# A change to a kernel

A Trainium2 kernel in raw Bass. Each change is traced through the code before it is run; then its result is given, and at the end why.

## The inputs

From the reference program:

~~~python
kernel_name = 'mk_adaln_d2_jaxref_r8_0b6299'
~~~

The reference program's inputs, by name, type and shape:

~~~text
L0_attn_x: float32 [2, 1024, 256]
L0_attn_Wq: float32 [256, 256]
L0_attn_bq: float32 [256]
L0_attn_Wk: float32 [256, 256]
L0_attn_bk: float32 [256]
L0_attn_Wv: float32 [256, 256]
L0_attn_bv: float32 [256]
L0_attn_Wo: float32 [256, 256]
L0_attn_bo: float32 [256]
L0_ffn_Wg: float32 [256, 8]
L0_ffn_w1: float32 [8, 256, 896]
L0_ffn_w3: float32 [8, 256, 896]
L0_ffn_w2: float32 [8, 896, 256]
L0_c: float32 [2, 256]
L0_wmod: float32 [256, 1536]
L1_attn_Wq: float32 [256, 256]
L1_attn_Wk: float32 [256, 256]
L1_attn_Wv: float32 [256, 256]
L1_attn_Wo: float32 [256, 256]
L1_attn_gamma: float32 [16]
L1_attn_beta: float32 [16]
L1_ffn_gate_w: float32 [4, 16, 256]
L1_ffn_expert_w: float32 [4, 16, 256, 256]
L1_c: float32 [2, 256]
L1_wmod: float32 [256, 1536]
~~~

## The kernel

This version passes the check below. Parts that the changes do not touch are left out, as marked.

~~~python
from contextlib import ExitStack
import concourse.bass as bass
from concourse import mybir
F32 = mybir.dt.float32
F32R = mybir.dt.float32r
BF16 = mybir.dt.bfloat16
U32 = mybir.dt.uint32
I32 = mybir.dt.int32
ALU = mybir.AluOpType
ACT = mybir.ActivationFunctionType
AX_X = mybir.AxisListType.X
P = 128
D = 256
KC = D // P
B = 2
S = 1024
TB = S // P
T = B * TB
HN = 16
HD = D // HN
# ... lines 21 to 24 left out
SLOT = 256
SLOTS = (T * P * 2 + E0 * (SLOT - 1)) // SLOT
E1 = 16
L1N = 4
PAIRS = E1 // 2
STK = 64
# ... lines 31 to 34 left out
C_ID, C_TRI, C_ONE, C_COS, C_SIN = 0, 128, 256, 384, 512
C_THR, C_SLOT, C_SC, C_BE, C_MQ, C_W = 640, 648, 672, 673, 801, 929
class Tally:
    def __init__(self, sem):
        self.sem, self.n, self.at = sem, 0, {}
    def plan(self, label, k=1):
        self.n += k
        self.at[label] = self.n
    def wait(self, eng, label):
        eng.wait_ge(self.sem, self.at[label])
def adaln_kernel(nc, x, cT0, wmod0, wqkv0, bqkv0, wo0, bo0, wg, w1, w3, w2,
                 cT1, wmod1, wqkv1, wo1, gamma, beta, gw1, ew1, consts, out):
    ctx = ExitStack()
    with ctx:
        def sem(name):
            return ctx.enter_context(nc.semaphore(name))
        def tally(name):
            return Tally(sem(name))
        def sb(name, shape, dt, scope=ctx):
            return scope.enter_context(nc.sbuf_tensor(name, shape, dt))
        PS = ctx.enter_context(nc.psum_tensor("PS", [P, 8, 512], F32))
# ... lines 56 to 58 left out
        X = sb("X", [P, T, D], F32)
        CST = sb("CST", [P, C_W], F32)
        IDB = sb("IDB", [P, P], BF16)
        MQB = sb("MQB", [P, P], BF16)
        BE = sb("BE", [P, P], F32R)
        CS = sb("CS", [P, 2, KC, B], F32)
        CB = sb("CB", [P, KC, B, P], F32)
        MOD = sb("MOD", [P, B, 3 * D], F32)
        STAT = sb("STAT", [P, T, 6], F32)
        MV = sb("MV", [P, T, 2], F32)
        SM = sb("SM", [P, 6, T], F32)
# ... lines 70 to 72 left out
        Q = sb("Q", [P, HN // 2, S], F32R, sa)
        K = [sb("KA", [P, HN // 2, S], F32R, sa), sb("KB", [P, HN // 2, S], F32R, sa)]
        V = sb("V", [P, TB, HN, HD + 1], F32, sa)
# ... lines 76 to 84 left out
        OT = sb("OT", [P, S], F32, sa)
        ON = sb("ON", [P, TB, D], F32, sa)
# ... lines 87 to 100 left out
        HR = [flat[:, 6144 + 256 * g:6400 + 256 * g] for g in range(2)]
# ... lines 102 to 110 left out
        WG = sb("WG", [P, KC, E0], F32, sf)
        HF = sb("HF", [P, T, D], F32, sf)
        W01 = sb("W01", [P, 2, T], F32, sf)
        IX = sb("IX", [P, 2, T], U32, sf)
        HG = sb("HG", [P, 2, KC, P], F32, sf)
# ... lines 116 to 137 left out
        XT = sb("XT", [P, 2, 2, D], F32, sf)
# ... lines 139 to 148 left out
        HH = sb("HH", [P, HC, SLOT], F32R, sf)
# ... lines 150 to 160 left out
        HR1 = sb("HR1", [P, 2, D], F32, sg)
        XH = sb("XH", [P, KC, T * P], F32R, sg)
        XL = sb("XL", [P, KC, T * P], F32R, sg)
        AC = sb("AC", [P, 2, T, D], F32, sg)
# ... lines 165 to 167 left out
        LT = sb("LT", [E1, T * P], F32, sg)
# ... lines 169 to 171 left out
        EX = sb("EX", [P, T, E1], F32, sg)
# ... lines 173 to 176 left out
        ER = sb("ER", [P, 2, KC, 2, D], F32, sg)
        EH = sb("EH", [P, 2, KC, 2, D], F32R, sg)
        EL = sb("EL", [P, 2, KC, 2, D], F32R, sg)
        OUT_T = sb("OUT_T", [P, 2, D], F32, sg)
        sg.close()
        USES = [("A", 0, 0), ("A", 0, 1), ("F", 0), ("A", 1, 0), ("A", 1, 1), ("F", 1)]
# ... lines 183 to 194 left out
        mod_ready = tally("mod_ready")
# ... lines 196 to 198 left out
        w_ready = tally("w_ready")
        sq_in = tally("sq_in")
        sq_out = tally("sq_out")
        fm_sq = tally("fm_sq")
# ... lines 203 to 208 stand in the diff
        ht_lo = tally("ht_lo")
        qkv_done = tally("qkv_done")
        q_ready = tally("q_ready")
        v_ready = tally("v_ready")
# ... lines 213 to 269 left out
        gw_hi = sem("gw_hi")
        gw_lo = sem("gw_lo")
        gt_mm = tally("gt_mm")
        gt_evac = tally("gt_evac")
        gt_tr = tally("gt_tr")
# ... lines 275 to 281 stand in the diff
        ex_mm = sem("ex_mm")
        wp_ready = sem("wp_ready")
        ev_a = sem("ev_a")
        ev_b = sem("ev_b")
        ln_tr = tally("ln_tr")
# ... lines 287 to 290 left out
        for n in range(4):
            mod_w.plan(n, 16)
            mod_mm.plan(n, B)
            mod_ready.plan((n, "rows"), 2 * B)
            for b in range(B):
                mod_ready.plan((n, b))
        for L in range(2):
# ... lines 298 to 300 left out
        for u in USES:
            if u[2:] != (1,):
                for what in (sq_in, sq_out, stats_ready):
                    what.plan(u[:2])
            for t in range(T if u[0] == "F" else TB):
# ... lines 306 to 311 stand in the diff
                    ht_lo.plan((u, t))
        for L, b in UNITS:
            if (L, b) == (0, 0):
                for what in ("ones", "KA", "KB"):
                    stage_init.plan((L, what))
# ... lines 317 to 388 left out
        for L, b in UNITS:
# ... lines 390 to 444 left out
            if (L, b) == (0, 1):
                for t in range(T):
                    x_new.plan(("F", 0, t))
        for l in range(L1N):
# ... lines 449 to 451 left out
            for t in range(T if l < L1N - 1 else 0):
                ln_tr.plan((l, t))
                ln_hi.plan((l, t))
                ln_lo.plan((l, t))
        def between(first):
            slots = [[] for _ in range(2 * T + 2)]
            after = 10 if first else T
            for t in range(T):
                if not first:
                    slots[t] += [("product", t), ("evac0", t)]
                    slots[t + 1].append(("evac1", t))
                else:
                    slots[t].insert(0, ("hat", t))
                    slots[t + 1].append(("normalise", t))
# ... lines 466 to 469 left out
            for c in range(4):
                slots[4 * c + 7] += [("gate", c), ("evac", c)]
                slots[4 * c + 8] += [("gate_rows", c), ("top", c), ("exp", c)]
                slots[4 * c + 9].append(("weights", c))
            return [x for slot in slots for x in slot]
        def run_between(l, parts):
            for what, x in between(l is None):
                if l == L1N - 1 and what not in ("product", "evac0", "evac1"):
# ... lines 478 to 495 stand in the diff
            def __call__(self, ins):
                self.n += 1
                ins.then_inc(self.sem, 1)
                self.eng.wait_ge(self.sem, self.n)
        block = ctx.enter_context(nc.Block())
        @block.sync
        def _(sp):
# ... lines 503 to 507 left out
            def attention_loads(L):
                wm, w, wo = (wmod0, wqkv0, wo0) if L == 0 else (wmod1, wqkv1, wo1)
                sp.dma_start(wmraw, wm[:, 0:3 * D].rearrange("(k p) n -> p k n", p=P)).then_inc(mod_w.sem, 16)
                if L == 0:
                    sp.dma_start(X[:, :, :], x.rearrange("(t p) d -> p t d", p=P)).then_inc(x_load, 16)
# ... lines 513 to 582 left out
            for l in range(L1N):
# ... lines 584 to 586 left out
            for par in range(2):
                for k in range(KC):
                    sp.dma_start(ER[:, par, k, :, :], ew_pairs[par, k]).then_inc(er_load[par], 16)
            with sp.Fori(0, L1N * PAIRS // 2 - 1, 1) as i:
                for par in range(2):
                    sp.wait_ge(er_lo, i * 2 + (par + 1))
                    for k in range(KC):
                        sp.dma_start(ER[:, par, k, :, :],
# ... lines 595 to 597 left out
                sp.wait_ge(o_ready, t + 1)
                sp.dma_start(out[t * P:(t + 1) * P, :], OUT_T[:, t % 2, :]).then_inc(stored[t % 2], 16)
            for par in range(2):
                sp.wait_ge(stored[par], 16 * T // 2)
# ... lines 602 to 607 stand in the diff
                        pool.wait_ge(dn_mm, SLOTS + 2)
                    pool.memset(V[:, :, :, HD:HD + 1], 1.0).then_inc(stage_init.sem, 1)
                    if L == 0:
                        stage_init.wait(pool, (L, "ones"))
                        pool.memset(K[0][STK:P, :, :].bitcast(F32), 0.0).then_inc(stage_init.sem, 1)
                        stage_init.wait(pool, (L, "KA"))
                        pool.memset(K[1][0:STK, :, :].bitcast(F32), 0.0).then_inc(stage_init.sem, 1)
                        stage_init.wait(pool, (L, "KB"))
                else:
# ... lines 617 to 623 stand in the diff
                for g in range(2):
                    pool.memset(QS[g][:, :, MH:STK], 0.0).then_inc(stage_init.sem, 1)
                    pool.memset(KS[g][:, :, MH:MH + 2], 1.0).then_inc(stage_init.sem, 1)
                    pool.memset(KS[g][:, :, MH + 2:STK], 0.0).then_inc(stage_init.sem, 1)
            def project(L, b):
# ... lines 629 to 635 stand in the diff
                        src = TQ[t % 2].rearrange("p (a h c) -> p a h c", a=2, h=HN)
                        pool.tensor_tensor(QS[t % 2][:, :, 2 * HD:3 * HD].bitcast(F32R), src[:, 0, :, :], QS[t % 2][:, :, 0:HD],
                                           ALU.subtract).then_inc(stage_lo.sem, 1)
                        pool.tensor_tensor(KS[t % 2][:, :, HD:2 * HD].bitcast(F32R), src[:, 1, :, :], KS[t % 2][:, :, 0:HD],
                                           ALU.subtract).then_inc(stage_lo.sem, 1)
            def mask(L, b):
# ... lines 642 to 650 left out
                for t in range(TB):
                    gated.wait(pool, (L, b, t))
                    tile = X[:, b * TB + t, :]
                    pool.tensor_tensor(tile, tile, GT2[:, t % 2, :], ALU.add).then_inc(x_new.sem, 1)
# ... lines 655 to 660 stand in the diff
                for c in range(2):
                    pool.indirect_dma_start(slot_in[:, :], bass.IndirectOffsetOnAxis(ap=IX[:, c, t:t + 1], axis=0),
                                            HF[:, t, :], None).then_inc(scattered, 16)
            def low_slot_weights(s, par):
                pool.wait_ge(dn_mm, s + 1)
                for n in (1, 2):
                    for h, (raw, hi, lo) in enumerate(split_steps(n, par)):
                        pool.wait_ge(ws_hi[n], s * 2 + (h + 1))
                        pool.tensor_tensor(lo, raw, hi.bitcast(F32), ALU.subtract).then_inc(ws_lo[n], 1)
            with pool.Fori(0, (SLOTS - 1) // 2, 1) as i:
# ... lines 671 to 681 left out
                                            ).then_inc(gathered[t % 2], 16)
            for b in range(B):
                project(1, b)
                mask(1, b)
# ... lines 686 to 695 stand in the diff
                        pool.wait_ge(er_hi, n + 1)
                        pool.wait_ge(ex_mm, n * T + T)
                        pool.tensor_tensor(EL[:, par, :, :, :], ER[:, par, :, :, :],
                                           EH[:, par, :, :, :].bitcast(F32), ALU.subtract).then_inc(er_lo, 1)
        @block.scalar
        def _(act):
            act.wait_ge(loaded, 48)
            act.activation(CS[:, :, :, :], CS[:, :, :, :], ACT.Silu).then_inc(silu_c, 1)
            def high_weights(L):
                w_load.wait(act, L)
                if L == 1:
# ... lines 707 to 712 left out
            def root(use):
                sq_in.wait(act, use)
                act.activation(SM[:, 1, :], SM[:, 0, :], ACT.Sqrt).then_inc(sq_out.sem, 1)
            def hat(use, t, h):
                if t >= 2 and use == ("F", 1):
                    tr_done.wait(act, (use, t - 2))
                act.activation(h, X[:, t, :], ACT.Identity, bias=SM[:, 4, t:t + 1],
                               scale=SM[:, 2, t:t + 1]).then_inc(x_hat.sem, 1)
            def transposed_hi(use, t):
                tr_done.wait(act, (use, t))
                if use == ("F", 0):
# ... lines 724 to 726 left out
                elif use == ("F", 1):
                    dst = XH[:, :, t * P:(t + 1) * P]
                else:
                    if t >= 2:
                        qkv_done.wait(act, use[1:] + (t - 2,))
                    dst = HTH[:, t % 2, :, :]
                act.activation(dst, tile_transposed(use, t).rearrange("p (k c) -> p k c", k=KC),
# ... lines 734 to 810 left out
            stats_ready.wait(act, ("F", 0))
# ... lines 812 to 854 left out
            for t in range(T):
# ... lines 856 to 861 left out
                rows = (slice(STK, P), slice(0, STK))[t % 2]
# ... lines 863 to 867 left out
            act.wait_ge(gw_load, 16 * L1N)
            act.activation(GWH[:, :, :, :], GR[:, :, :, :], ACT.Copy).then_inc(gw_hi, 1)
            def high_pair(n, par, count):
                act.wait_ge(er_load[par], count)
                act.wait_ge(ex_mm, n * T + T)
                act.activation(EH[:, par, :, :, :], ER[:, par, :, :, :], ACT.Copy).then_inc(er_hi, 1)
# ... lines 874 to 878 left out
            def gate_exp_(l, c):
                gt_max.wait(act, (l, c))
                tiles = EX[:, 4 * c:4 * c + 4, :]
                act.activation(tiles, tiles, ACT.Exp).then_inc(gt_exp.sem, 1)
            def layer_input_hi(l, t):
                ln_tr.wait(act, (l, t))
# ... lines 885 to 888 left out
            stats_ready.wait(act, ("F", 1))
# ... lines 890 to 902 left out
        def _(dve):
# ... lines 904 to 922 left out
            def modulation_rows(n):
                mod_mm.wait(dve, n)
                for b in range(B):
                    src = modulation_of(b)
                    dve.tensor_copy(MOD[:, b, 0:D], src[:, 0:D]).then_inc(mod_ready.sem, 1)
                    dve.tensor_scalar(MOD[:, b, D:2 * D], src[:, D:2 * D], 1.0, None, ALU.add).then_inc(mod_ready.sem, 1)
                mod_ready.wait(dve, (n, "rows"))
            def modulation_gate(n):
                for b in range(B):
# ... lines 932 to 936 left out
                    dve.scalar_tensor_tensor(out=MOD[:, b, 2 * D:3 * D], in0=GT2[:, 1, :], scalar=-1.0,
                                             in1=GT2[:, 0, :], op0=ALU.add, op1=ALU.mult).then_inc(mod_ready.sem, 1)
                    mod_ready.wait(dve, (n, b))
            def fold_feature_map():
                w_load.wait(dve, 1)
                heads = {k: wraw[:, k, 0:2 * D].rearrange("p (h c) -> p h c", c=HD) for k in range(KC)}
                for k in range(KC):
                    link(dve.tensor_tensor(heads[k], heads[k], GB[:, 0, None, :].to_broadcast([P, 2 * HN, HD]), ALU.mult))
                    link(dve.tensor_reduce(FS[:, k, :], heads[k], AX_X, ALU.add))
                    dve.scalar_tensor_tensor(out=heads[k], in0=FS[:, k, :, None].to_broadcast([P, 2 * HN, HD]), scalar=-1.0 / HD,
                                             in1=heads[k], op0=ALU.mult, op1=ALU.add).then_inc(w_folded, 1)
                dve.memset(BZ[:, :].bitcast(F32), 0.0)
                dve.memset(braw[0:2, 2 * D:3 * D], 0.0)
                link(dve.tensor_reduce(FS[:, KC, 0:1], GB[:, 1, :], AX_X, ALU.add))
                link(dve.tensor_scalar(FS[:, KC, 1:2], FS[:, KC, 0:1], -1.0 / HD, None, ALU.mult))
                dve.tensor_scalar(braw[0:2, 0:2 * D].rearrange("p (h c) -> p h c", c=HD),
                                  GB[0:2, 1, None, :].to_broadcast([2, 2 * HN, HD]), FS[0:2, KC, 1:2], None,
                                  ALU.add).then_inc(w_folded, 1)
            def low_weights(L):
                w_hi.wait(dve, L)
                dve.tensor_tensor(WL[:, :, :], wraw, WH[:, :, :].bitcast(F32), ALU.subtract).then_inc(w_ready.sem, 1)
                dve.tensor_tensor(WOL[:, :, :], woraw, WOH[:, :, :].bitcast(F32), ALU.subtract).then_inc(w_ready.sem, 1)
                for dst, raw in ((BZ, braw), (BOZ, boraw))[:2 - L]:
                    dve.scalar_tensor_tensor(out=dst[0:2, :], in0=dst[0:2, :].bitcast(F32), scalar=CST[0:2, C_SC:C_SC + 1],
                                             in1=raw[0:2, :], op0=ALU.mult, op1=ALU.add).then_inc(w_ready.sem, 1)
            def refine(y, v, tmp):
                link(dve.tensor_tensor(tmp, y, y, ALU.mult))
                link(dve.tensor_tensor(tmp, tmp, v, ALU.mult))
                link(dve.tensor_scalar(tmp, tmp, -0.5, 1.5, ALU.mult, ALU.add))
                link(dve.tensor_tensor(y, y, tmp, ALU.mult))
            def tile_statistics(t):
                link(dve.bn_stats(STAT[:, t, :], X[:, t, :]))
                link(dve.bn_aggr(MV[:, t, :], STAT[:, t, :]))
            def statistics(use):
                dve.tensor_scalar(SM[:, 0, :], MV[:, :, 1], LN_EPS, None, ALU.add).then_inc(sq_in.sem, 1)
                sq_out.wait(dve, use)
                link(dve.reciprocal(SM[:, 2, :], SM[:, 1, :]))
                refine(SM[:, 2, :], SM[:, 0, :], SM[:, 3, :])
# ... lines 975 to 980 stand in the diff
                          else (HTH[:, t % 2, :, :], HTL[:, t % 2, :, :]))
                dve.tensor_tensor(lo, tile_transposed(use, t).rearrange("p (k c) -> p k c", k=KC), hi.bitcast(F32),
                                  ALU.subtract).then_inc(ht_lo.sem, 1)
            def rotate(b, t):
# ... lines 985 to 990 left out
                dve.tensor_tensor(TA.rearrange("p (h c) -> p h c", c=HD), src,
                                  cos[:, None, :].to_broadcast([P, 2 * HN, HD]), ALU.mult)
                tb = TB_.rearrange("p (h c) -> p h c", c=HD)
                for o in range(2):
                    last = dve.tensor_tensor(tb[:, :, o:HD:2], src[:, :, 1 - o:HD:2],
                                             sin[:, None, o:HD:2].to_broadcast([P, 2 * HN, HD // 2]), ALU.mult)
                link(last)
                dve.tensor_tensor(TQ[t % 2], TA, TB_, ALU.add).then_inc(q_ready.sem, 1)
            def feature_map(b, t):
                fm_sq.wait(dve, (b, t))
                link(dve.tensor_reduce(FS[:, 3, :], SQ[t % 2].rearrange("p (h c) -> p h c", c=HD), AX_X, ALU.add))
                dve.tensor_scalar(FS[:, 0, :], FS[:, 3, :], 1.0 / HD, LN_EPS, ALU.mult, ALU.add).then_inc(fm_in.sem, 1)
# ... lines 1003 to 1005 left out
                link(dve.tensor_scalar(FS[:, 4, 0:HN], FS[:, 4, 0:HN], 0.25, None, ALU.mult))
                dve.tensor_tensor(TQ[t % 2].rearrange("p (h c) -> p h c", c=HD),
                                  PS[:, 2 + t % 2, :].rearrange("p (h c) -> p h c", c=HD),
                                  FS[:, 4, :, None].to_broadcast([P, 2 * HN, HD]), ALU.mult).then_inc(q_ready.sem, 1)
# ... lines 1010 to 1016 left out
            def project(L, b):
                use = ("A", L, b)
# ... lines 1019 to 1036 left out
            def attend(L, b):
                last_max = (L, b, "max", 0, TB - 1, 3, 1)
                for st in STEPS[L]:
# ... lines 1040 to 1042 left out
                    elif st[0] == "msc":
# ... lines 1044 to 1048 left out
                        dve.tensor_tensor(MS[:, :, 1, :].bitcast(F32R), MX[:, 1, :, :], MS[:, :, 0, :],
                                          ALU.subtract).then_inc(ms_ready.sem, 1)
# ... lines 1051 to 1057 left out
                    if st[0] == "st" and on_vector(L, st):
# ... lines 1059 to 1067 left out
                        dve.tensor_tensor(dst, src, dst, ALU.mult).then_inc(p_dve.sem, 1)
                    if st[0] == "otr":
# ... lines 1070 to 1080 left out
                        dve.tensor_tensor(ON[:, 4 * half:4 * half + 4, 64 * g:64 * g + 64].rearrange("p t (j c) -> p t j c", j=4),
                                          src[:, :, :, 0:HD], rc[:, :, :, None].to_broadcast([P, 4, 4, HD]),
                                          ALU.mult).then_inc(on_ready.sem, 1)
                for t in range(TB + 3):
                    if t < TB:
                        ont_hi.wait(dve, (L, b, t))
                        dve.tensor_tensor(HTL[:, t % 2, :, :],
                                          PS[:, bank[(L, b, "ont", t)], 0:D].rearrange("p (k c) -> p k c", k=KC),
                                          HTH[:, t % 2, :, :].bitcast(F32), ALU.subtract).then_inc(ont.sem, 1)
                    if 1 <= t <= TB:
                        pr_done.wait(dve, (L, b, t - 1))
                        if t >= 3:
                            x_new.wait(dve, ("A", L, b, t - 3))
                        dve.tensor_tensor(GT2[:, (t - 1) % 2, :], PS[:, (t - 1) % 2, 0:D], MOD[:, b, 2 * D:3 * D],
                                          ALU.mult).then_inc(gated.sem, 1)
                    if b == 1 and t >= 3:
                        x_new.wait(dve, ("A", L, b, t - 3))
# ... lines 1098 to 1100 left out
            for t in range(T):
                last = dve.bn_stats(STAT[:, t, :], X[:, t, :])
# ... lines 1103 to 1107 left out
            statistics(("A", 0))
# ... lines 1109 to 1115 left out
            dve.memset(R2[:, :, :], BIG)
            link(dve.memset(PRE[:, :, :], 0.0))
            link(dve.memset(OF[:, :], 0.0))
            modulation_rows(1)
# ... lines 1120 to 1126 stand in the diff
            for t in range(T):
                last = dve.max(T8[:, t, :], LG[:, t, 0:E0])
            link(last)
            dve.tensor_copy(R2[:, :, 0:2], T8[:, :, 0:2])
            dve.tensor_copy(R1[:, :, 0:1], T8[:, :, 0:1])
            link(dve.tensor_tensor(WT[:, 1, :], T8[:, :, 1], T8[:, :, 0], ALU.subtract))
# ... lines 1133 to 1140 left out
            link(dve.tensor_tensor(A1[:, :, :], MM[:, :, :], A0[:, :, :], ALU.subtract))
            dve.wait_ge(gate_exp, 1)
            link(dve.tensor_scalar(WT[:, 1, :], WT[:, 0, :], 1.0, None, ALU.add))
            link(dve.reciprocal(W01[:, 0, :], WT[:, 1, :]))
            link(dve.tensor_tensor(W01[:, 1, :], W01[:, 0, :], WT[:, 0, :], ALU.mult))
# ... lines 1146 to 1148 left out
            for t in range(T):
                link(dve.tensor_tensor(PRE[:, t + 1, :], PRE[:, t, :], TOT[:, t, :], ALU.add))
            link(dve.tensor_tensor(CMP[:, :, :], PRE[:, T, :, None].to_broadcast([P, E0, 8]),
                                   CST[:, None, C_THR:C_THR + 8].to_broadcast([P, E0, 8]), ALU.is_gt))
            link(dve.tensor_reduce(NT[:, :], CMP[:, :, :], AX_X, ALU.add))
            for e in range(E0):
                link(dve.tensor_tensor(OF[:, e + 1:e + 2], OF[:, e:e + 1], NT[:, e:e + 1], ALU.add))
            link(dve.tensor_tensor(POS[:, :, :], WIN[:, :, :], PRE[:, 0:T, :], ALU.add))
# ... lines 1157 to 1168 left out
            def low_slot_weights(s, par, h):
                dve.wait_ge(ws_hi[0], s * 2 + (h + 1))
                raw, hi, lo = split_steps(0, par)[h]
                dve.tensor_tensor(lo, raw, hi.bitcast(F32), ALU.subtract).then_inc(ws_lo[0], 1)
            def low_slot_rows(s, par):
                dve.wait_ge(xs_hi, s + 1)
                dve.tensor_tensor(XTL[:, par, :, :], PS[:, 6, :].rearrange("p (k c) -> p k c", k=KC),
                                  XTH[:, par, :, :].bitcast(F32), ALU.subtract).then_inc(xs_lo, 1)
            def hidden_gate(s, c):
# ... lines 1178 to 1180 left out
                dve.tensor_tensor(GG[:, c % 3, :], PS[:, c % 4, SLOT:2 * SLOT], SI[:, c % 2, :], ALU.mult).then_inc(up_gate, 1)
            def hidden_low(s, c):
                dve.wait_ge(up_hi, s * HC + (c + 1))
                dve.tensor_tensor(HL[:, c, :], GG[:, c % 3, :], HH[:, c, :].bitcast(F32), ALU.subtract).then_inc(up_lo, 1)
# ... lines 1185 to 1213 left out
            for t in range(T):
                dve.wait_ge(gathered[t % 2], 32 * (t // 2 + 1))
                dve.wait_ge(g_first, t + 1)
                if t >= 2:
                    x_new.wait(dve, ("F", 0, t - 2))
                dve.scalar_tensor_tensor(out=GT2[:, 1, :], in0=G0[:, t % 2, 1, :], scalar=W01[:, 1, t:t + 1], in1=GT[:, t % 2, :],
                                         op0=ALU.mult, op1=ALU.add).then_inc(g_used, 1)
                dve.wait_ge(g_used, t + 1)
                link(dve.tensor_tensor(GT2[:, 0, :], GT2[:, 1, :], MOD[:, t // TB, 2 * D:3 * D], ALU.mult))
                dve.tensor_tensor(X[:, t, :], X[:, t, :], GT2[:, 0, :], ALU.add).then_inc(x_new.sem, 1)
                x_new.wait(dve, ("F", 0, t))
# ... lines 1225 to 1231 left out
            statistics(("A", 1))
# ... lines 1233 to 1237 left out
            statistics(("F", 1))
            modulation_gate(3)
            def gate_top(l, c):
                gt_tr.wait(dve, (l, c))
                tiles = slice(4 * c, 4 * c + 4)
                dve.tensor_copy(LGT[:, tiles, :], PS[:, 7, 0:4 * E1].rearrange("p (t e) -> p t e", t=4)).then_inc(gt_read.sem, 1)
# ... lines 1244 to 1247 left out
                dve.tensor_tensor(EX[:, tiles, :], LGT[:, tiles, :], M8[:, tiles, 0:1].to_broadcast([P, 4, E1]),
                                  ALU.subtract).then_inc(gt_max.sem, 1)
# ... lines 1250 to 1252 left out
                dve.tensor_tensor(MK[:, tiles, :], RPL[:, tiles, :], LGT[:, tiles, :], ALU.not_equal)
            def gate_weights(l, c):
                gt_exp.wait(dve, (l, c))
                tiles = slice(4 * c, 4 * c + 4)
                link(dve.tensor_reduce(SU[:, 0, tiles], EX[:, tiles, :], AX_X, ALU.add))
                link(dve.reciprocal(SU[:, 1, tiles], SU[:, 0, tiles]))
# ... lines 1259 to 1271 stand in the diff
            def pair_weights(l, pair, par, first):
                dve.tensor_copy(WP[:, par, :, :], WD[:, l % 2, :, bass.ds(first, 2)]).then_inc(wp_ready, 1)
                dve.wait_ge(wp_ready, pair)
            def layer_input_lo(l, t):
                ln_hi.wait(dve, (l, t))
                dve.tensor_tensor(XL[:, :, t * P:(t + 1) * P], PS[:, t % 2, 0:D].rearrange("p (k c) -> p k c", k=KC),
                                  XH[:, :, t * P:(t + 1) * P].bitcast(F32), ALU.subtract).then_inc(ln_lo.sem, 1)
# ... lines 1279 to 1287 stand in the diff
                dve.wait_ge(ev_b, (L1N * PAIRS - 1) * T + T + t + 1)
                if t >= 2:
# ... lines 1290 to 1296 stand in the diff
                    for par in (1, 0):
                        n = i * 2 + (l * PAIRS + 2 - par)
                        pair_weights(l, i * 2 + (l * (PAIRS - 1) + 2 - par), par, i * 4 + 2 * (2 - par))
                        for s in range(T + 1):
                            if s < T:
                                accumulate(l, n, WP[:, par, :, :], 0, s)
                            if s:
                                accumulate(l, n, WP[:, par, :, :], 1, s - 1)
                last_pair = (l + 1) * PAIRS - 1
                pair_weights(l, (l + 1) * (PAIRS - 1), 1, E1 - 2)
                run_between(l, {"evac0": lambda t: accumulate(l, last_pair, WP[:, 1, :, :], 0, t),
                                "evac1": lambda t: accumulate(l, last_pair, WP[:, 1, :, :], 1, t),
                                "lo": lambda t: layer_input_lo(l, t), "finish": result, **next_parts(l + 1)})
        @block.tensor
        def _(pe):
            pe.sem_inc(dn_mm, 2)
            pe.sem_inc(ex_mm, 2 * T)
            def exact(out_, pairs, first=True, last=True):
                for n, (a, w) in enumerate(pairs):
                    ins = pe.matmul(out_, a, w, start=first and n == 0, stop=last and n == len(pairs) - 1,
                                    skip_group_check=True)
                return ins
            def modulation(n, batches=range(B)):
# ... lines 1320 to 1322 left out
                for b in batches:
                    for c, (c0, width) in enumerate(((0, 512), (512, 256))):
                        for k in range(KC):
                            ins = pe.matmul(PS[:, 2 + 2 * b + c, 0:width], CB[:, k, b, :], w[:, k, c0:c0 + width],
                                            start=k == 0, stop=k == KC - 1)
                    ins.then_inc(mod_mm.sem, 1)
            def normalised_transposes(use, t, h):
                h_ready.wait(pe, (use, t))
                before = t - transposes_in_flight(use)
                if before >= 0:
                    (ht_hi if use == ("F", 0) else ht_lo).wait(pe, (use, before))
                for k in range(KC):
                    ins = pe.transpose(tile_transposed(use, t)[:, k * P:(k + 1) * P], h[:, k * P:(k + 1) * P], ident)
                ins.then_inc(tr_done.sem, 1)
# ... lines 1337 to 1339 left out
            def max_products(L, b, st):
                _, g, i, j = st
                pair, keys = 2 * g + j // 2, K[j % 2]
                for c, (c0, w) in enumerate(max_chunks(i)):
# ... lines 1344 to 1346 left out
                    ins = pe.matmul(PS[:, to, 0:w], Q[:, pair, i * P:(i + 1) * P], keys[:, pair, c0:c0 + w],
                                    start=True, stop=not last, skip_group_check=True)
                    if last:
                        ins = pe.matmul(PS[:, to, w - P:w], IDB[:, :], MQB[:, :], start=False, stop=True,
                                        skip_group_check=True)
                    ins.then_inc(max_mm.sem, 1)
            def project(L, b):
                use = ("A", L, b)
                w_ready.wait(pe, L)
                if b:
                    x_new.wait(pe, ("A", L, 0, TB - 1))
                for s in range(TB + 4):
# ... lines 1359 to 1365 left out
                    if 0 <= s - 1 < TB:
                        t = s - 1
                        ht_lo.wait(pe, (use, t))
# ... lines 1369 to 1371 left out
                        for dst, c0, c1 in ((qk, 0, 2 * D), (v, 2 * D, 3 * D)):
# ... lines 1373 to 1377 left out
                            ins = exact(dst, [(a[:, t % 2, k, :], w[:, k, c0:c1]) for k in range(KC)
                                              for a, w in ((HTH, WH), (HTH, WL), (HTL, WH))], first=not biased)
                        ins.then_inc(qkv_done.sem, 1)
                    for st in early_maxes(L, s, 1):
                        max_products(L, b, st)
                    if 0 <= s - 3 < TB:
                        t = s - 3
                        stage_lo.wait(pe, (L, b, t))
                        for n, (what, src) in enumerate((("q", QS), ("k", KS))):
                            for h in range(2):
# ... lines 1388 to 1392 left out
                                for a in range(4):
                                    pair = 4 * h + a
                                    ins = pe.transpose(PS[:, 6 + h, a * P:(a + 1) * P],
                                                       src[t % 2][:, 2 * pair:2 * pair + 2, :].rearrange("p h c -> p (h c)"),
                                                       ident)
                                ins.then_inc(stk_tr.sem, 1)
# ... lines 1399 to 1401 left out
            def attend(L, b):
                for st in STEPS[L]:
# ... lines 1404 to 1411 left out
                    elif st[0] == "st":
# ... lines 1413 to 1417 left out
                        for c in range(2):
# ... lines 1419 to 1422 left out
                            ins = pe.matmul(PS[:, to, lo - 512 * c:512], keys[:, pair, k * P:(k + 1) * P], Q[:, pair, lo:hi],
                                            start=True, stop=True)
                        ins.then_inc(st_done.sem, 1)
                    elif st[0] == "pv":
# ... lines 1427 to 1430 left out
                        for c in range(2):
# ... lines 1432 to 1434 left out
                            for j in range(4):
                                ins = pe.matmul(PS[32 * j:32 * j + HD + 1, 4 + c, lo - 512 * c:512], V[:, k, 4 * g + j, :],
                                                PR[:, k % 2, j, lo:hi], start=k == 0, stop=k == 4 * c + 3,
                                                skip_group_check=True)
                        ins.then_inc(pv_done.sem, 1)
                    elif st[0] == "otr":
# ... lines 1441 to 1443 left out
                        for a in range(4):
                            t = 4 * half + a
                            ins = pe.transpose(PS[:, bank[key], a * P:(a + 1) * P], OT[:, t * P:(t + 1) * P], ident)
                        ins.then_inc(o_tr.sem, 1)
                on_ready.wait(pe, (L, b, "otr", NQ - 1, 1))
                for t in range(TB + 1):
                    if t < TB:
                        free((L, b, "ont", t))
                        for k in range(KC):
                            ins = pe.transpose(PS[:, bank[(L, b, "ont", t)], k * P:(k + 1) * P], ON[:, t, k * P:(k + 1) * P], ident)
                        ins.then_inc(on_tr.sem, 1)
                    if t:
# ... lines 1456 to 1461 left out
                        exact(dst, [(a[:, (t - 1) % 2, k, :], w[:, k, :]) for k in range(KC)
                                    for a, w in ((HTH, WOH), (HTH, WOL), (HTL, WOH))], first=L == 1).then_inc(pr_done.sem, 1)
# ... lines 1464 to 1468 left out
            for L, b in UNITS[:2]:
                mod_ready.wait(pe, (0, 1))
# ... lines 1471 to 1473 left out
            for s in range(T + 1):
                if s < T:
                    normalised_transposes(("F", 0), s, HF[:, s, :])
                if s:
                    t = s - 1
                    ht_hi.wait(pe, (("F", 0), t))
                    for k in range(KC):
                        ins = pe.matmul(PS[:, 6, t * E0:(t + 1) * E0], HG[:, t % 2, k, :], WG[:, k, :],
                                        start=k == 0, stop=k == KC - 1)
                    ins.then_inc(lg_mm, 1)
# ... lines 1484 to 1487 left out
            def slot_transposes(par, pair):
                pe.wait_ge(xs_load[par], pair * 16 + 16)
                for k in range(KC):
                    for a in range(2):
                        ins = pe.transpose(PS[:, 6, k * SLOT + a * P:k * SLOT + (a + 1) * P], XT[:, par, a, k * P:(k + 1) * P], ident)
                ins.then_inc(xs_tr, 1)
            def slot_up(s, par, c):
# ... lines 1495 to 1498 left out
                for n in range(2):
# ... lines 1500 to 1502 left out
                    ins = exact(PS[:, c % 4, n * SLOT:(n + 1) * SLOT],
                                [(w[:, par, n, k, cols], r[:, par, k, :]) for k in range(KC)
                                 for w, r in ((H13, XTH), (H13, XTL), (L13, XTH))])
                ins.then_inc(up_mm, 1)
            def slot_down(s, par):
                pe.wait_ge(y_evac, s + 1)
                pe.wait_ge(ws_lo[2], s * 2 + 2)
                for c in range(HC):
                    pe.wait_ge(up_lo, s * HC + (c + 1))
                    for a in range(2):
                        cols = slice(a * P, (a + 1) * P)
                        ins = exact(PS[:, 4 + a, 0:D], [(HH[:, c, cols], H2[:, par, c, :]), (HH[:, c, cols], L2[:, par, c, :]),
                                                        (HL[:, c, cols], H2[:, par, c, :])], first=c == 0, last=c == HC - 1)
                ins.then_inc(dn_mm, 1)
            mod_ready.wait(pe, (1, 1))
# ... lines 1518 to 1531 left out
            for L, b in UNITS[2:]:
                mod_ready.wait(pe, (2, 1))
# ... lines 1534 to 1536 left out
            def gate_logits(l, c):
# ... lines 1538 to 1540 left out
                else:
                    ht_lo.wait(pe, (("F", 1), last))
# ... lines 1543 to 1547 left out
            def gate_rows(l, c):
# ... lines 1549 to 1551 left out
                for a in range(4):
                    t = 4 * c + a
                    ins = pe.transpose(PS[:, 7, a * E1:(a + 1) * E1], LT[:, t * P:(t + 1) * P], CST[0:E1, C_ID:C_ID + E1])
                ins.then_inc(gt_tr.sem, 1)
            def product(n, par, t):
                pe.wait_ge(ev_b, n * T + (t + T - 3))
                cols = slice(t * P, (t + 1) * P)
                exact(PS[:, 2 + t % 4, :], [(r[:, k, cols], w[:, par, k, :, :].rearrange("p e m -> p (e m)"))
                                            for k in range(KC) for r, w in ((XH, EH), (XH, EL), (XL, EH))]
                      ).then_inc(ex_mm, 1)
            def output_transposes(l, t):
                pe.wait_ge(ev_b, ((l + 1) * PAIRS - 1) * T + T + t + 1)
                if t >= 2:
                    ln_lo.wait(pe, (l, t - 2))
                for k in range(KC):
                    ins = pe.transpose(PS[:, t % 2, k * P:(k + 1) * P], AC[:, l % 2, t, k * P:(k + 1) * P], ident)
                ins.then_inc(ln_tr.sem, 1)
            mod_ready.wait(pe, (3, 1))
            def next_parts(l):
                def first_product(t):
                    if t == 0:
                        pe.wait_ge(er_lo, l * PAIRS + 1)
# ... lines 1574 to 1577 left out
            for l in range(L1N):
                with pe.Fori(0, PAIRS // 2 - 1, 1) as i:
                    for par in (1, 0):
                        n = i * 2 + (l * PAIRS + 2 - par)
                        pe.wait_ge(er_lo, n + 1)
# ... lines 1583 to 1645 left out
~~~

## The check

Each version is built for the chip and then run in the instruction-level simulator with its race detector on. The run must end, and the outputs must be finite and agree with the reference within bounds. A version can fail by a data race, a semaphore race, a deadlock, NaN or inf, wrong values, a read of memory that it has not written, or a refusal by the build. The simulator fills memory that was never written with NaN and refuses most reads of bytes that still belong to an earlier tile. The race detector takes semaphore waits and drains, with what follows from them, as order. Queue order serves between TensorE's matmuls and transposes, except in the row-tile case below; on another engine it does not order a compute instruction's write after an earlier compute instruction's read, whatever the distance. It also counts as data races, when nothing orders them, two engines on one PSUM bank and 32-partition quadrant, reads included; two matmuls from different row tiles of one tiling mode into one bank and quadrant; and two Pool instructions in which different Q7 cores both read or both write the same 16 partitions, the cores being counted from each operand's start partition. A wait on an engine's compute instruction covers its earlier compute instructions. Most reads of SBUF or PSUM bytes last written under another tensor's name are refused, padding included.

## Change 1, to the kernel above

~~~diff
--- before.py
+++ after.py
@@ -203,6 +203,7 @@
         fm_in = tally("fm_in")
         fm_out = tally("fm_out")
         x_hat = tally("x_hat")
+        scaled = tally("scaled")
         h_ready = tally("h_ready")
         tr_done = tally("tr_done")
         ht_hi = tally("ht_hi")
@@ -275,7 +276,6 @@
         gt_read = tally("gt_read")
         gt_max = tally("gt_max")
         gt_exp = tally("gt_exp")
-        acc_zero = sem("acc_zero")
         er_load = [sem("er_load0"), sem("er_load1")]
         er_hi = sem("er_hi")
         er_lo = sem("er_lo")
@@ -306,6 +306,7 @@
                 h_ready.plan((u, t))
                 if u[0] == "F":
                     x_hat.plan((u, t))
+                    scaled.plan((u, t))
                 tr_done.plan((u, t))
                 ht_hi.plan((u, t))
                 if u != ("F", 0):
@@ -478,18 +479,12 @@
                     what = "finish" if what == "lo" else None
                 if what in parts:
                     parts[what](x)
-        def normalised(eng, use, t, h, steps_done):
-            t0 = 0 if use[0] == "F" else use[2] * TB
-            b = (t0 + t) // TB
-            if use[0] == "F":
-                x_hat.wait(eng, (use, t))
-            else:
-                if t >= 2:
-                    tr_done.wait(eng, (use, t - 2))
-                steps_done(eng.tensor_scalar(h, X[:, t0 + t, :], SM[:, 2, t0 + t:t0 + t + 1], SM[:, 4, t0 + t:t0 + t + 1],
-                                             ALU.mult, ALU.add))
-            steps_done(eng.tensor_tensor(h, h, MOD[:, b, D:2 * D], ALU.mult))
-            eng.tensor_tensor(h, h, MOD[:, b, 0:D], ALU.add).then_inc(h_ready.sem, 1)
+        def scale_tile(eng, use, t, h, done):
+            b = ((0 if use[0] == "F" else use[2] * TB) + t) // TB
+            done(eng.tensor_tensor(h, h, MOD[:, b, D:2 * D], ALU.mult))
+        def shift_tile(pool, use, t, h):
+            b = ((0 if use[0] == "F" else use[2] * TB) + t) // TB
+            pool.tensor_tensor(h, h, MOD[:, b, 0:D], ALU.add).then_inc(h_ready.sem, 1)
         class Links:
             def __init__(self, eng, sem_):
                 self.eng, self.sem, self.n = eng, sem_, 0
@@ -602,6 +597,20 @@
         @block.gpsimd
         def _(pool):
             link = Links(pool, pool_chain)
+            def normalised(L, b, t):
+                use, x_tile, h = ("A", L, b), b * TB + t, HR[t % 2]
+                if t >= 2:
+                    tr_done.wait(pool, (use, t - 2))
+                link(pool.tensor_scalar(h, X[:, x_tile, :], SM[:, 2, x_tile:x_tile + 1], SM[:, 4, x_tile:x_tile + 1],
+                                        ALU.mult, ALU.add))
+                scale_tile(pool, use, t, h, link)
+                shift_tile(pool, use, t, h)
+            def ffn_shifts(n, tile_of):
+                use = ("F", n)
+                mod_ready.wait(pool, (2 * n + 1, "rows"))
+                for t in range(T):
+                    scaled.wait(pool, (use, t))
+                    shift_tile(pool, use, t, tile_of(t))
             def stage(L, b):
                 if b == 0:
                     if L == 1:
@@ -617,7 +626,7 @@
                     pv_done.wait(pool, (L, 0, "pv", NQ - 1, TB - 1))
                 stats_ready.wait(pool, ("A", L))
                 mod_ready.wait(pool, (2 * L, "rows"))
-                normalised(pool, ("A", L, b), 0, HR[0], link)
+                normalised(L, b, 0)
                 if b == 0:
                     w_ready.wait(pool, L)
                     mod_mm.wait(pool, 2 * L)
@@ -629,7 +638,7 @@
                 stage(L, b)
                 for s in range(TB + 2):
                     if s + 1 < TB:
-                        normalised(pool, ("A", L, b), s + 1, HR[(s + 1) % 2], link)
+                        normalised(L, b, s + 1)
                     if s >= 2:
                         t = s - 2
                         stage_hi.wait(pool, (L, b, t))
@@ -655,6 +664,7 @@
             for b in range(B):
                 project(0, b)
                 mask(0, b)
+            ffn_shifts(0, lambda t: HF[:, t, :])
             pool.wait_ge(idx_ready, 3)
             pool.wait_ge(zeroed, 16 * SLOTS)
             for t in range(T):
@@ -686,10 +696,8 @@
             x_new.wait(pool, ("A", 1, 1, TB - 1))
             pool.wait_ge(gw_hi, 1)
             pool.tensor_tensor(GWL[:, :, :, :], GR[:, :, :, :], GWH[:, :, :, :].bitcast(F32), ALU.subtract).then_inc(gw_lo, 1)
+            ffn_shifts(1, lambda t: HR1[:, t % 2, :])
             for l in range(L1N):
-                if l >= 2:
-                    ln_tr.wait(pool, (l - 2, T - 1))
-                pool.memset(AC[:, l % 2, :, :], 0.0).then_inc(acc_zero, 1)
                 with pool.Fori(0, PAIRS // 2, 1) as i:
                     for par in range(2):
                         n = i * 2 + (l * PAIRS + par)
@@ -975,6 +983,9 @@
                 dve.scalar_tensor_tensor(out=SM[:, 4, :], in0=MV[:, :, 0], scalar=-1.0, in1=SM[:, 2, :],
                                          op0=ALU.mult, op1=ALU.mult).then_inc(stats_ready.sem, 1)
                 stats_ready.wait(dve, use)
+            def ffn_scale(n, t, h):
+                x_hat.wait(dve, (("F", n), t))
+                scale_tile(dve, ("F", n), t, h, lambda ins: ins.then_inc(scaled.sem, 1))
             def transposed_lo(use, t):
                 ht_hi.wait(dve, (use, t))
                 hi, lo = ((XH[:, :, t * P:(t + 1) * P], XL[:, :, t * P:(t + 1) * P]) if use == ("F", 1)
@@ -1120,7 +1131,7 @@
             spread(1)
             statistics(("F", 0))
             for t in range(T):
-                normalised(dve, ("F", 0), t, HF[:, t, :], link)
+                ffn_scale(0, t, HF[:, t, :])
             modulation_gate(1)
             dve.wait_ge(lg_mm, T)
             link(dve.tensor_copy(LG[:, :, 0:E0], PS[:, 6, 0:T * E0].rearrange("p (t e) -> p t e", t=T)))
@@ -1259,13 +1270,16 @@
                 weights = WD[:, l % 2, tiles, :]
                 link(dve.tensor_tensor(weights, EX[:, tiles, :], MK[:, tiles, :], ALU.mult))
                 link(dve.tensor_tensor(weights, weights, SU[:, 1, tiles, None].to_broadcast([P, 4, E1]), ALU.mult))
-            def accumulate(l, n, weights, e, t):
+            def accumulate(l, n, weights, e, t, first=False):
                 if e == 0:
                     dve.wait_ge(ex_mm, n * T + (2 * T + t + 1))
                     dve.wait_ge(ev_b, n * T + (t + 1))
                 else:
                     dve.wait_ge(ev_a, n * T + (t + 1))
                 acc = AC[:, l % 2, t, :]
+                if first:
+                    dve.tensor_scalar(acc, PS[:, 2 + t % 4, 0:D], weights[:, t, 0:1], None, ALU.mult).then_inc(ev_a, 1)
+                    return
                 dve.scalar_tensor_tensor(out=acc, in0=PS[:, 2 + t % 4, e * D:(e + 1) * D],
                                          scalar=weights[:, t, e:e + 1], in1=acc, op0=ALU.mult,
                                          op1=ALU.add).then_inc((ev_a, ev_b)[e], 1)
@@ -1279,9 +1293,7 @@
             def next_parts(l):
                 weights = WD[:, l % 2, :, 0:2]
                 def first_evac(t):
-                    if t == 0:
-                        dve.wait_ge(acc_zero, l + 1)
-                    accumulate(l, l * PAIRS, weights, 0, t)
+                    accumulate(l, l * PAIRS, weights, 0, t, first=True)
                 return {"top": lambda c: gate_top(l, c), "weights": lambda c: gate_weights(l, c),
                         "next_evac0": first_evac, "next_evac1": lambda t: accumulate(l, l * PAIRS, weights, 1, t)}
             def result(t):
@@ -1290,7 +1302,7 @@
                     dve.wait_ge(stored[t % 2], 16 * (t // 2))
                 link(dve.tensor_tensor(GT2[:, t % 2, :], AC[:, (L1N - 1) % 2, t, :], MOD[:, t // TB, 2 * D:3 * D], ALU.mult))
                 dve.tensor_tensor(OUT_T[:, t % 2, :], X[:, t, :], GT2[:, t % 2, :], ALU.add).then_inc(o_ready, 1)
-            run_between(None, {"normalise": lambda t: normalised(dve, ("F", 1), t, HR1[:, t % 2, :], link),
+            run_between(None, {"normalise": lambda t: ffn_scale(1, t, HR1[:, t % 2, :]),
                                "lo": lambda t: transposed_lo(("F", 1), t), **next_parts(0)})
             for l in range(L1N):
                 with dve.Fori(0, PAIRS // 2 - 1, 1) as i:
~~~

### Trace

**Step 1. The diff, hunk by hunk.**
- A tally `scaled` is added. `acc_zero` is dropped.
- `scaled.plan((u, t))` is added for the F uses: 16 counts for F0, 16 for F1.
- `normalised` is split into `scale_tile` (multiply by MOD columns D:2D) and `shift_tile` (add MOD columns 0:D, increments `h_ready`).
- Pool gains a local `normalised(L, b, t)` and `ffn_shifts(n, tile_of)`. `project` and `stage` call the new form.
- `ffn_shifts(0, ...)` on HF follows `mask(0, 1)` and precedes the scatter.
- `ffn_shifts(1, ...)` on HR1 follows GWL and precedes the expert loop. The AC memset and its `ln_tr` wait go.
- DVE gains `ffn_scale`, used for F0 and F1.
- `accumulate(..., first=True)` writes AC with `tensor_scalar` and no read. The `acc_zero` wait goes.

**Step 2. Do the attention tiles keep their order?** Tile 0 of (0,0) runs tensor_scalar, link, multiply, link, add with `h_ready` += 1. The wait `tr_done.wait(pool, (use, t - 2))` stands for t >= 2. Tiles 1 and 7 have the same sequence as before, with `x_tile` = b*8 + t. Nothing changes.

**Step 3. F0: HF and the counts.** ACT writes HF[t] and increments `x_hat`. DVE waits for it, multiplies, and increments `scaled` to t+1. Pool waits `scaled`, adds, and increments `h_ready`. PE waits `h_ready`. Use order A00, A01, F0 matches Pool's program order, so the `h_ready` counts are 8, 16, then 17 to 32. Each write of HF[t] follows the previous one by a semaphore.

Does the scatter read a finished HF? It is issued from Pool, and queue order alone would not serve. It waits `idx_ready` >= 3, raised on DVE by the index work. DVE waits `lg_mm` = T before the routing. PE reaches that after `ht_hi` of all tiles, hence after their transposes and after every `h_ready`. The chain covers the 16 Pool adds.

Can `modulation_rows(2)` overwrite MOD under the Pool reads? It follows `dve.wait_ge(lg_mm, T)` on DVE, which covers them and DVE's own reads too. `modulation_gate(1)` writes only columns 2D:3D. The rows being read are awaited: (1,"rows") is 6 + 4 = 10 and (3,"rows") is 18 + 4 = 22.

**Step 4. AC without the memset.** For l = 0, tile 0, DVE writes the whole AC[:, 0, 0, :] from PSUM bank 2, columns 0:256, with scalar `weights[:, 0, 0:1]`. The operands are fp32, with one PSUM input and a [P,1] SBUF scalar, which VectorE may read. `ev_a` gets its one increment, so later counts hold. Then e = 1 waits `ev_a` and reads AC under its own name. All 16 tiles are written before being read.

The removed wait for `ln_tr(l - 2, T - 1)`: at l = 2 the slot AC[0] was read by `output_transposes(0, t)`. DVE ran `layer_input_lo(0, t)` for all t earlier, each behind `ln_hi`, and ACT's `layer_input_hi` waits `ln_tr`. The reads are done. The same holds for l = 3 with layer 1.

Previous owners of AC's bytes at l = 0: DVE passes `ex_mm`, whose first product waits `er_lo` >= 1, which Pool raises after its attention work. That order is at least as strong as before.

**Step 5. F1: can every engine advance?** Pool now runs GWL, then `ffn_shifts(1)` for t = 0..15, and only then the loop with `EL ... .then_inc(er_lo, 1)`. So the first `er_lo` increment needs Pool to pass `scaled.wait(pool, (("F",1), 15))`.

What does `scaled` 15 need? DVE's `ffn_scale(1, 15, ...)` is the part ("normalise", 15), and `slots[t + 1].append(("normalise", t))` puts it in slot 16. It waits `x_hat` 15. ACT's `hat` for t = 15 waits `tr_done` of (F1, 13), since `if t >= 2 and use == ("F", 1)`. HR1 has two slots.

What does DVE do before slot 16? `run_between(None, ...)` also carries `**next_parts(0)`, so "next_evac0" and "next_evac1" are interleaved. The lines that place them, 466 to 469, are left out. What is printed bounds them: `after = 10 if first else T`, and the list has 2T + 2 = 34 slots, indices 0 to 33. If they sit at after + t + d, the non-first case at t = 15 gives 31 + d <= 33, so d <= 2. In the first case part 0 therefore lies in slots 10 to 12. This agrees with ("weights", 0) in slot 9, which makes the weights of tiles 0 to 3 ready just ahead of slot 10.

**Step 6. The run at slots 10 to 12.** DVE meets `accumulate(0, 0, weights, 0, 0, first=True)`, which waits `ex_mm` >= 2*16 + 1 = 33. `pe.sem_inc(ex_mm, 2 * T)` gives 32, so product 0 must complete. PE's `first_product(0)` has `pe.wait_ge(er_lo, 0 * 8 + 1)`.

Could `er_lo` be primed elsewhere? SP reloads ER[par] after `er_lo` >= i*2 + par + 1, and PE waits `er_lo` >= n + 1 for pair n. Both count from zero, and the printed PE primes are only `dn_mm` and `ex_mm`. The only increment shown is Pool's.

Pool at that time has shifted the tiles DVE scaled in slots up to about 12, that is about tiles 0 to 11, and waits for the next `scaled`. DVE cannot give it, being held at `ex_mm` 33. The ring is: Pool waits `scaled` (DVE), DVE waits `ex_mm` (PE), PE waits `er_lo` (Pool).

**Step 7. Is there an escape?** ACT running ahead does not help, since DVE issues in order. PE is held too: the transposes of tile 13 cannot sensibly precede hat 13 in slot 13, which is past product 0, so ACT's hat 15 is stuck as well. In the version before, Pool's memset and EL for pair 0 had no F1 tile in the way, EL's own waits being `er_hi` and the primed `ex_mm` >= 16, so overlapping from slot 10 was safe. F0 has no such overlap: its 16 scales run straight through on DVE.

**Step 8. Weighing.** The F0 chain, MOD reuse and AC's first write all close. The F1 phase has a wait cycle that does not depend on timing. One unseen element is the exact slot of the next products, and `after = 10` with the list length bounds that well below slot 16. No race or wrong value was found earlier in the run. The forecast is a deadlock in the transition into the dense expert layers.

Verdict before the run: it deadlocks (chance of passing: 5 in 100).

### Result

The version deadlocked.

~~~text
DeadlockException: Deadlock detected!
simulate(): machine quiescent with 24 timeline(s) still parked — deadlock:
  core 0 I-16657: parked on SemWait { wait: SyncWait { sync_type: semaphore, id: 207, ant_name: Some("er_lo"), wait_mode: sem_ge_imm, wait_value: Some(1), wait_reg: None }, receive_overhead_ns: 12 }
  core 0 I-19258: parked on SemWait { wait: SyncWait { sync_type: semaphore, id: 207, ant_name: Some("er_lo"), wait_mode: sem_ge_reg, wait_value: None, wait_reg: Some("SP_tmp_347") }, receive_overhead_ns: 0 }
  core 0 I-2145: parked on SemWait { wait: SyncWait { sync_type: semaphore, id: 122, ant_name: Some("scaled"), wait_mode: sem_ge_imm, wait_value: Some(26), wait_reg: None }, receive_overhead_ns: 35 }
  core 0 I-4736: parked on SemWait { wait: SyncWait { sync_type: semaphore, id: 124, ant_name: Some("tr_done"), wait_mode: sem_ge_imm, wait_value: Some(57), wait_reg: None }, receive_overhead_ns: 8 }
[cut]
~~~

## Trying a fix

Steps 5 to 7 found this ring. `er_lo` 1 is PE's first product; `scaled` 26 is 16 + 10, Pool's F1 tile 9; `tr_done` 57 is 48 + 9, tile 8. Pair 0's EL must precede shift 9; other pairs may follow all shifts.

~~~diff
--- before.py
+++ after.py
@@ -606,8 +606,8 @@
                 scale_tile(pool, use, t, h, link)
                 shift_tile(pool, use, t, h)
-            def ffn_shifts(n, tile_of):
+            def ffn_shifts(n, tile_of, tiles=range(T)):
                 use = ("F", n)
                 mod_ready.wait(pool, (2 * n + 1, "rows"))
-                for t in range(T):
+                for t in tiles:
                     scaled.wait(pool, (use, t))
                     shift_tile(pool, use, t, tile_of(t))
@@ -697,13 +697,18 @@
             pool.wait_ge(gw_hi, 1)
             pool.tensor_tensor(GWL[:, :, :, :], GR[:, :, :, :], GWH[:, :, :, :].bitcast(F32), ALU.subtract).then_inc(gw_lo, 1)
-            ffn_shifts(1, lambda t: HR1[:, t % 2, :])
+            def low_pair(n, par):
+                pool.wait_ge(er_hi, n + 1)
+                pool.wait_ge(ex_mm, n * T + T)
+                pool.tensor_tensor(EL[:, par, :, :, :], ER[:, par, :, :, :],
+                                   EH[:, par, :, :, :].bitcast(F32), ALU.subtract).then_inc(er_lo, 1)
+            ffn_shifts(1, lambda t: HR1[:, t % 2, :], range(9))
+            low_pair(0, 0)
+            ffn_shifts(1, lambda t: HR1[:, t % 2, :], range(9, T))
+            low_pair(1, 1)
             for l in range(L1N):
-                with pool.Fori(0, PAIRS // 2, 1) as i:
+                with pool.Fori(1 if l == 0 else 0, PAIRS // 2, 1) as i:
                     for par in range(2):
                         n = i * 2 + (l * PAIRS + par)
-                        pool.wait_ge(er_hi, n + 1)
-                        pool.wait_ge(ex_mm, n * T + T)
-                        pool.tensor_tensor(EL[:, par, :, :, :], ER[:, par, :, :, :],
-                                           EH[:, par, :, :, :].bitcast(F32), ALU.subtract).then_inc(er_lo, 1)
+                        low_pair(n, par)
         @block.scalar
         def _(act):
~~~

Pool does nine shifts, then raises `er_lo` to 1 behind the primed `ex_mm` count, so PE, DVE and ACT can finish F1. Pair 1 follows the last shift; layer 0's loop starts at i = 1, so `er_lo` still totals 32. The risks are the unseen place of ACT's first `er_hi`, which likely precedes its wait for `tr_done` 57, the loop's nonzero start, and a race in the first write of AC that the deadlock hid. Chance of passing: 88 in 100.

The patched version passed the check.

The run confirms that the ring is gone and that no race in AC's first write was hidden behind it; the patched version was not run on a chip. The patch cures the fault and keeps the whole change. In Pool's order shift 9 now stands behind pair 0's `EL`; pair 1's `EL` stays behind all the shifts, as in the change. The forecast's place for ACT's first `er_hi` rested on left-out lines. F0 has no interleaved product and needs no such mend.

## Why change 1 failed

The rule that decides, from the code and the message: each engine meets its waits in program order, so a release placed behind a wait that needs that release never comes. Before the change DVE shifted the F1 tiles, and none of Pool's printed waits ahead of the first `EL` named an F1 tile. A chip would hang too, as the Trainium skill's hang guide lists unsatisfiable semaphore waits; not run there.

The trace in hindsight. The forecast was right, and steps 5 and 6 decided it. Step 6 is false in "that is about tiles 0 to 11": Pool was waiting for tile 9, so it had shifted tiles 0 to 8 only. The slot of the first next product rested on left-out lines; the stop before ("normalise", 9) in slot 10 fits the lower end of "slots 10 to 12". Step 3's placing of `modulation_rows(2)` after `lg_mm` also rested on left-out lines; the pass of the patched version found no race there, but does not show the place. The recount of 10 and 22 for `mod_ready`, 33 for `ex_mm` and 34 slots holds.

To carry over. When per-tile work moves to an engine that later releases another engine's first product, check whether the consumers interleave that product with the same tiles; if so, the release must stand ahead of the new engine's wait for any tile whose work comes only after that product.
